# A change to a kernel

A Trainium2 kernel in raw Bass. Each change is traced through the code before it is run; then its result is given, and at the end why.

## The inputs

From the reference program:

~~~python
kernel_name = 'mk_decoder_postln_d2_seqx_r4_bc47c2'
~~~

The reference program's inputs, by name, type and shape:

~~~text
x: float32 [8, 100, 256]
ctx_1024: float32 [8, 361, 256]
mask_Bx1xSxS2_ik1: int32 [8, 1, 100, 361]
L0_attn_Wa_w: float32 [64, 256]
L0_attn_Wa_b: float32 [64]
L0_attn_B_w: float32 [64, 256]
L0_attn_C_w: float32 [256, 64]
L0_attn_D_w: float32 [256, 256]
L0_xattn_Wq: float32 [256, 256]
L0_xattn_bq: float32 [256]
L0_xattn_Wk: float32 [256, 256]
L0_xattn_bk: float32 [256]
L0_xattn_Wv: float32 [256, 256]
L0_xattn_bv: float32 [256]
L0_xattn_Wo: float32 [256, 256]
L0_xattn_bo: float32 [256]
L0_ffn_gate_w: float32 [8, 256]
L0_ffn_expert_w: float32 [8, 256, 256]
L0_ffn_expert_b: float32 [8, 256]
L0_ffn_combine_w: float32 [256, 256]
L1_attn_norm_w: float32 [4, 256]
L1_attn_W_in: float32 [4, 1024, 256]
L1_attn_conv_w: float32 [4, 512, 4]
L1_attn_conv_b: float32 [4, 512]
L1_attn_W_x: float32 [4, 96, 512]
L1_attn_W_dt: float32 [4, 512, 64]
L1_attn_b_dt: float32 [4, 512]
L1_attn_A_log: float32 [4, 512, 16]
L1_attn_D: float32 [4, 512]
L1_attn_W_out: float32 [4, 256, 512]
L1_xattn_Wq: float32 [256, 256]
L1_xattn_bq: float32 [256]
L1_xattn_Wk: float32 [256, 256]
L1_xattn_bk: float32 [256]
L1_xattn_Wv: float32 [256, 256]
L1_xattn_bv: float32 [256]
L1_xattn_Wo: float32 [256, 256]
L1_xattn_bo: float32 [256]
L1_ffn_clip_x: float32 [1]
L1_ffn_clip_down: float32 [1]
L1_ffn_w_gate: float32 [704, 256]
L1_ffn_w_up: float32 [704, 256]
L1_ffn_w_down: float32 [256, 704]
~~~

## The kernel

This version passes the check below. Parts that the changes do not touch are left out, as marked.

~~~python
from contextlib import ExitStack
import concourse.bass as bass
from concourse import mybir
ALU = mybir.AluOpType
ACT = mybir.ActivationFunctionType
F32 = mybir.dt.float32
BF16 = mybir.dt.bfloat16
I32 = mybir.dt.int32
AX = mybir.AxisListType
RMAX = bass.bass_isa.ReduceOp.max
B, S, D = 8, 100, 256
SK = 361
T = B * S
P = 128
KD = D // P
NST = 64
H, DK = 16, 16
KC = 3
SKP = KC * P
E, TOP = 8, 2
NL = 4
DI = 512
CD = DI // P
RK, NS, DC = 64, 16, 4
G = 2
GB = B // G
GT = GB * S
I = 704
IC = 8
IP = I // IC
QMAX = 127.0
LN_EPS = 1e-5
CLIP_EPS = 1e-12
MASKED = -1e30
ROUND = 12582912.0
SET_EXP_LN = 6
SET_EXP_TANH = 0
SET_SILU = 18
SET_SOFTPLUS = 24
SEGMENT = 4
NQ = NS // SEGMENT
QUAD = 4
QUADS = H // QUAD
LAG_A = 4
RING = 5
UNITS = NQ * CD
LAG_R = 2
BX, HS = 3, 4
DVE_C = (0, 1, 2, 4, 6, 10, 11, 12, 14, 15)
RESET = 1e30
SLOWEST = 1e-27
AT = {
    "K": (0, 1),
    "V": (2, 3, 4),
    "Kc": (0, 1),
    "Vc": (2, 3, 4),
    "Q": 6,
    "Qc": 6,
    "C": 4,
    "SM": 5,
    "O": 6,
    "N1": 6,
    "N1e": 8,
    "XT": 9,
    "LG": 10,
    "G": 11,
    "E": (10, 11, 12, 13),
    "M": (11, 12, 13, 14),
    "MT": 16,
    "CM": 17,
    "N2": 17,
    "N2e": 19,
    "1x": 4,
    "1xe": 6,
    "1XT": 7,
    "1XTc": 7,
    "1Q": 9,
    "1Qc": 9,
    "1O": 5,
    "1N": 6,
    "1Ne": 8,
    "1A": 9,
    "1FT": 11,
    "1FTc": 11,
    "pO": 3,
    "vR": 4,
    "aK": 3,
    "aQ": 5,
    "gN": 6,
    "aH": 6,
    "pT": 7,
    "aT": 7,
    "pX": (7, 7, 8, 8, 10, 10, 11, 11),
    "aC": (8, 8, 9, 9),
    "vC": (8, 9),
    "aS": 11,
    "pB": 11,
    "aB": 12,
    "pD": (12, 12, 13, 13),
    "aD": 13,
    "aA": 14,
    "gA": 15,
    "gD": (14, 15, 16, 17),
    "vY": (6, 10, 14, 18),
}
def wait(eng, sem, value):
    if isinstance(value, int) and value <= 0:
        return
    eng.wait_ge(sem, value)
class Steps:
    def __init__(self, eng, sem):
        self.eng, self.sem, self.n = eng, sem, 0
    def mark(self, ins):
        ins.then_inc(self.sem, 1)
        self.n += 1
    def settle(self):
        self.eng.wait_ge(self.sem, self.n)
class Region:
    def __init__(self, tensor, at=0):
        self.t, self.at = tensor, at
    def take(self, *shape, dtype=F32):
        n = 1
# ... lines 123 to 136 left out
def decoder(nc, inp, out):
    ctx = ExitStack()
    with ctx:
        def sem(name):
            return ctx.enter_context(nc.semaphore(name))
        def sb(name, shape, dt=F32):
            return ctx.enter_context(nc.sbuf_tensor(name, shape, dt))
        ps = ctx.enter_context(nc.psum_tensor("ps", [P, 8, 512], F32))
# ... lines 145 to 147 left out
        ident = sb("ident", [P, P])
# ... lines 149 to 157 left out
        WORDS = 45400
# ... lines 159 to 165 left out
        aT = front.take(2, QUAD * KC * S)
# ... lines 167 to 197 left out
        hs = mam.take(HS, SEGMENT * GT)
        delta = mam.take(G, CD, GT)
        dx = mam.take(G, CD, GT)
        xc = mam.take(G, CD, GT)
        sz = mam.take(G, CD, GT)
        y2 = mam.take(CD, GT)
# ... lines 204 to 216 left out
        dgd = tail.take(CD, P)
# ... lines 218 to 236 left out
        bc_dram = nc.dram_tensor("bc_scratch", (G, 2, NS, GT), F32)
# ... lines 238 to 247 left out
        N_CONST = 17
        N_ATTN, N_MOE = 8, 4
        STEPS = range(-H, H * (B + 1) + 6)
        EARLY, REST = STEPS[:5], STEPS[5:]
        def pre(g, at):
            k, r = divmod(g - at, H)
            return (k + 1,) if r == 0 and 0 <= k + 1 < B else ()
        def fin(g, at):
            k, r = divmod(g - at, H)
            return (k - 1,) if r == 0 and 0 <= k - 1 < B else ()
        def has_head(v):
            return 0 <= v < B * H
        def has_quad(n):
            return 0 <= n < B * QUADS
        class Attn:
# ... lines 263 to 316 left out
            def bank(self, b, name):
                return RING + self.place[b, name] % 3
            def full(self, b, name):
                return self.place[b, name] + 1
            def wait_free(self, eng, b, name):
                wait(eng, self.prod_free[self.place[b, name] % 3], self.place[b, name] // 3)
            def wait_read(self, eng, b, name):
                eng.wait_ge(self.prod_free[self.place[b, name] % 3], self.place[b, name] // 3 + 1)
            def freed(self, b, name):
                return self.prod_free[self.place[b, name] % 3]
        attn = [Attn(0), Attn(1)]
        def rows(kc):
            return min(P, SK - kc * P)
        def load_attn(sp, layer):
            for dst, name in ((wq, "Wq"), (wk, "Wk"), (wv, "Wv"), (wo, "Wo"), (bq, "bq"), (bk, "bk")):
                sp.dma_start(dst[:], inp[f"L{layer}_{name}"]).then_inc(ld_attn, 16)
            sp.dma_start(bvb[:, :], inp[f"L{layer}_bv"].to_broadcast([P, D])).then_inc(ld_attn, 16)
            sp.dma_start(bob[:, :], inp[f"L{layer}_bo"].to_broadcast([S, D])).then_inc(ld_attn, 16)
        def load_ctx(sp, a, b, par):
            if b >= 2:
                sp.wait_ge(a.prod_full, a.full(b - 2, "V2"))
            sp.dma_start(ctxT[:, par], inp["ctxT"][b]).then_inc(a.ctx_in[par], 16)
            if a.layer == 1:
                if b >= 2:
                    sp.wait_ge(a.mask_ready, b - 1)
                sp.dma_start(mk[0:S, par], inp["mask"][b]).then_inc(a.ctx_in[par], 16)
        def ctx_rest(sp, a):
            for b in range(2, B):
                load_ctx(sp, a, b, b % 2)
        def step(ins):
            vstep.mark(ins)
            vstep.settle()
        class Norms:
            def __init__(self):
                self.begun = self.rooted = self.ended = 0
        norms = Norms()
        def norm_start(par, z, whole=True):
            V = nc.vector
            st = stat[0:S, par]
            step(V.bn_stats(st[:, 0:6], z))
            V.memset(held[0:1, 0:1], 0.0)
            ins = V.bn_aggr(st[:, 6:8], st[:, 0:6])
            if whole:
                ins.then_inc(n_stat, 1)
                norms.begun += 1
            else:
                vstep.mark(ins)
        def norm_root(pool, par, many=1):
            G_ = nc.gpsimd
# ... lines 366 to 368 left out
            def mark(ins, k):
                ins.then_inc(n_step, 1)
                pool.wait_ge(n_step, 5 * (n - 1) + k)
# ... lines 372 to 378 left out
            G_.tensor_tensor(y, y, t, ALU.mult).then_inc(n_root, 1)
        def norm_end(dve, par, z, dst, done, again=False):
            norms.ended += not again
            st = stat[0:S, par]
            dve.wait_ge(n_root, norms.ended)
            nc.vector.tensor_scalar(dst, z, st[:, 6:7], st[:, 9:10], ALU.subtract, ALU.mult).then_inc(done, 1)
        held = sb("held", [1, 1])
        a_bias = sem("a_bias")
        def table(act, which):
            act.add_instruction(mybir.InstLoadActFuncSet(
                name=nc.get_next_instruction_name(), act_func_set_id=which, engine=mybir.EngineType.Activation))
        def mm(outp, lhsT, rhs, first, last):
            return nc.tensor.matmul(outp, lhsT, rhs, start=first, stop=last)
        def pe_k(pe, a, b, par, c):
            if c == 0:
                half = 8 * (a.layer + 1)
                pe.wait_ge(a.ctx_in[par], half * b + half * (2 - par))
            n = f"K{c}"
            a.wait_free(pe, b, n)
            o = ps[:, a.bank(b, n), 0:SK]
            for k in range(KD):
                last = mm(o, wk[:, k, c * P:(c + 1) * P], ctxT[:, par, k], k == 0, k == KD - 1)
            last.then_inc(a.prod_full, 1)
        def pe_v(pe, a, b, par, kc):
            n = f"V{kc}"
            a.wait_free(pe, b, n)
            o = ps[0:rows(kc), a.bank(b, n), 0:D]
            for k in range(KD):
                last = mm(o, ctxT[:, par, k, kc * P:kc * P + rows(kc)], wv[:, k, :], k == 0, k == KD - 1)
            last.then_inc(a.prod_full, 1)
        def pe_q(pe, a, b, par):
            for c in range(KD):
                n = f"Q{c}"
                a.wait_free(pe, b, n)
                o = ps[:, a.bank(b, n), 0:S]
                for k in range(KD):
                    rhs = (qT_in[:, k, bass.ds(b * S, S)] if a.layer == 0 else x2T[:, par, k * S:(k + 1) * S])
                    last = mm(o, wq[:, k, c * P:(c + 1) * P], rhs, k == 0, k == KD - 1)
                last.then_inc(a.prod_full, 1)
        def head_of(qd, i):
            c, e = divmod(qd, 2)
            return 8 * c + 2 * i + e
        def pe_scores(pe, a, n):
            b, qd = divmod(n, QUADS)
            par = b % 2
            if qd == 0:
                for name in ("K1", "V2", "Q0", "Q1"):
                    a.wait_read(pe, b, name)
                if a.layer == 1:
                    pe.wait_ge(a.mask_ready, b + 1)
            wait(pe, a.exp_ready, n * QUAD)
            for i in range(QUAD):
                r = slice(32 * i, 32 * i + 32)
# ... lines 432 to 436 left out
        def pe_probs(pe, a, n, r):
            b, qd = divmod(n, QUADS)
            name = f"T{qd}{r}"
            a.wait_free(pe, b, name)
            for k in range(QUAD):
                i, kc = divmod(r * QUAD + k, KC)
                if k == 0 or kc == 0:
                    pe.wait_ge(a.prob_ready[i // 2], 2 * n + i % 2 + 1)
                last = nc.tensor.transpose(ps[:, a.bank(b, name), k * S:(k + 1) * S],
                                           es[0:S, (n * QUAD + i) % 8, kc * P:(kc + 1) * P], ident[0:S, 0:S])
            last.then_inc(a.prod_full, 1)
        def pe_values(pe, a, n):
            b, qd = divmod(n, QUADS)
            for r in range(KC):
                a.wait_read(pe, b, f"T{qd}{r}")
            if qd == 0:
                wait(pe, a.cT_ready, b)
            for kc in range(KC):
                for i in range(QUAD):
                    last = mm(ps[32 * i:32 * i + 32, 4, qd * S:(qd + 1) * S],
                              vv[:, b % 2, kc * H + head_of(qd, i), :],
                              aT[:, n % 2, (i * KC + kc) * S:(i * KC + kc + 1) * S], kc == 0, kc == KC - 1)
            last.then_inc(a.av_full, 1)
        def pe_sums(pe, a, b):
            pe.wait_ge(a.cT_ready, b + 1)
            a.wait_free(pe, b, "SM")
            mm(ps[:, a.bank(b, "SM"), 0:4 * S], spread, cT[:, b % 2], True, True).then_inc(a.prod_full, 1)
        def pe_o(pe, a, b, par):
            if a.layer == 0:
                a.wait_read(pe, b, "SM")
            else:
                pe.wait_ge(a.cT_ready, b + 1)
            a.wait_free(pe, b, "O")
            for qd in range(4):
                last = mm(ps[0:S, a.bank(b, "O"), 0:D], cT[:, par, qd * S:(qd + 1) * S], wo[:, qd, :], qd == 0, qd == 3)
            last.then_inc(a.prod_full, 1)
        def pe_turn(pe, a, b, name, src):
            a.wait_free(pe, b, name)
            for k in range(KD):
                last = nc.tensor.transpose(ps[:, a.bank(b, name), k * S:(k + 1) * S], src[:, k * P:(k + 1) * P],
                                           ident[0:S, 0:S])
            last.then_inc(a.prod_full, 1)
        def pe_logits(pe, a, b, par):
            a.wait_read(pe, b, "XT")
            a.wait_free(pe, b, "LG")
            for k in range(KD):
                last = mm(ps[0:S, a.bank(b, "LG"), 0:E], x2T[:, par, k * S:(k + 1) * S], gatew[:, k], k == 0, k == KD - 1)
            last.then_inc(a.prod_full, 1)
        def pe_experts(pe, a, b, par, j):
            n = f"E{j}"
            if b == 0 and j == 0:
                pe.wait_ge(a_bias, 10)
            a.wait_free(pe, b, n)
            o = ps[0:S, a.bank(b, n), :]
            for k in range(KD):
                mm(o, x2T[:, par, k * S:(k + 1) * S], exw[:, k, j * 2 * D:(j + 1) * 2 * D], k == 0, False)
            mm(o, ones3[0:65, :], exb3[0:65, j * 2 * D:(j + 1) * 2 * D], False, True).then_inc(a.prod_full, 1)
        def pe_combine(pe, a, b, par):
            a.wait_read(pe, b, "MT")
            a.wait_free(pe, b, "CM")
            for k in range(KD):
                last = mm(ps[0:S, a.bank(b, "CM"), 0:D], mxT[:, par, k * S:(k + 1) * S], cmw[:, k, :], k == 0, k == KD - 1)
            last.then_inc(a.prod_full, 1)
# ... lines 500 to 549 left out
        def pe_xt(pe, b):
            pe.wait_ge(z1_out, b + 1)
            if b >= 2:
                pe.wait_ge(xt_ready, b - 1)
            elif b == 0:
                pe.wait_ge(h_ready, G)
                pe.wait_ge(consts, N_CONST)
            for k in range(KD):
                last = nc.tensor.transpose(ps[:, 2 + b % 2, k * S:(k + 1) * S], x_tok[:, b, k * P:(k + 1) * P],
                                           ident[0:S, 0:S])
            last.then_inc(xt_full, 1)
        def act_k(act, a, b, par, c):
            n = f"K{c}"
            act.wait_ge(a.prod_full, a.full(b, n))
            if c == 0:
                wait(act, a.s_full, (b - 1) * QUADS)
            nc.scalar.activation(kT[:, par, c], ps[:, a.bank(b, n), 0:SK], ACT.Identity,
                                 bias=bk[:, c:c + 1], scale=1.0).then_inc(a.freed(b, n), 1)
        def act_exp(act, a, v):
            n, i = divmod(v, QUAD)
            act.wait_ge(a.max_ready, 2 * n + i // 2 + 1)
            nc.scalar.activation(es[0:S, v % 8, 0:SK], ps[0:S, i, 0:SK], ACT.Exp,
                                 bias=hstat[0:S, n % 2, 0, i:i + 1], scale=1.0,
                                 accum_out=hstat[0:S, n % 2, 1, i:i + 1]).then_inc(a.exp_ready, 1)
        def act_probs(act, a, n, r):
            b, qd = divmod(n, QUADS)
            name = f"T{qd}{r}"
            act.wait_ge(a.prod_full, a.full(b, name))
            wait(act, a.av_full, n - 1)
            nc.scalar.activation(aT[:, n % 2, r * QUAD * S:(r + 1) * QUAD * S], ps[:, a.bank(b, name), 0:QUAD * S],
                                 ACT.Copy).then_inc(a.freed(b, name), 1)
        def act_turn(act, a, b, name, dst, scale=1.0):
            act.wait_ge(a.prod_full, a.full(b, name))
            nc.scalar.activation(dst, ps[:, a.bank(b, name), 0:KD * S], ACT.Copy, scale=scale).then_inc(a.freed(b, name), 1)
        def act_attn(act, a, steps=STEPS):
            for g in steps:
# ... lines 586 to 596 left out
                if a.layer == 0:
# ... lines 598 to 605 left out
                    for j in range(E // 2):
                        for b in fin(g, AT["E"][j]):
                            act.wait_ge(a.prod_full, a.full(b, f"E{j}"))
                            wait(act, a.so_free, b * 4 + j - 1)
                            nc.scalar.activation(so[0:S, j % 2], ps[0:S, a.bank(b, f"E{j}"), :], ACT.Tanh,
                                                 scale=0.5).then_inc(a.th_ready, 1)
# ... lines 612 to 623 left out
        def act_xt(act, b):
            act.wait_ge(xt_full, b + 1)
            nc.scalar.activation(qT_in[:, :, b * S:(b + 1) * S],
                                 ps[:, 2 + b % 2, 0:KD * S].rearrange("p (k t) -> p k t", k=KD),
                                 ACT.Copy).then_inc(xt_ready, 1)
        def pool_scale(pool, a, n, i, k):
            pool.wait_ge(a.rs_ready, n + 1)
            for j in range(i, i + k):
                e = es[0:S, (n * QUAD + j) % 8, 0:SK]
                rs = hstat[0:S, n % 2, 2, j:j + 1]
                ready = a.prob_ready[j // 2]
                nc.gpsimd.tensor_scalar(e, e, rs, 1.0, ALU.mult, ALU.mult).then_inc(ready, 1)
# ... lines 636 to 652 left out
        def pool_bias_parts(pool):
            G_ = nc.gpsimd
            def cast(n, r0, r1):
                G_.tensor_scalar(exb3[r0:r1, :], exb[r0:r1, :], 1.0, 1.0, ALU.mult, ALU.mult).then_inc(a_bias, 1)
                pool.wait_ge(a_bias, n)
            def left(n, r0, r1):
                G_.tensor_tensor(exb[r0:r1, :], exb[r0:r1, :], exb3[r0:r1, :], ALU.subtract).then_inc(a_bias, 1)
                pool.wait_ge(a_bias, n)
# ... lines 661 to 672 left out
        def pool_front(pool):
            for b in range(B):
                norm_root(pool, b % 2)
            pool.wait_ge(ld_attn, 16 * N_ATTN)
            for b in range(B):
                pool.wait_ge(xt_full, b + 1)
                nc.gpsimd.tensor_tensor(x_tok[:, b, :], x_tok[:, b, :], bob[:, :], ALU.add).then_inc(xo_ready, 1)
            pool_bias_parts(pool)
            pool_attn(pool, attn[0])
            mam_pool(pool)
            attn1_pool(pool)
            ffn_pool(pool)
        def dve_v(dve, a, b, par, kc):
            n = f"V{kc}"
            r = rows(kc)
            dve.wait_ge(a.prod_full, a.full(b, n))
            if kc == 0:
                wait(dve, a.av_full, (b - 1) * QUADS)
            nc.vector.tensor_tensor(vv[0:r, par, kc * H:(kc + 1) * H, 0:DK],
                                    ps[0:r, a.bank(b, n), 0:D].rearrange("p (h d) -> p h d", h=H),
                                    bvb[0:r, :].rearrange("p (h d) -> p h d", h=H), ALU.add).then_inc(a.freed(b, n), 1)
        def dve_q(dve, a, b, par):
            for c in range(KD):
                n = f"Q{c}"
                dve.wait_ge(a.prod_full, a.full(b, n))
                nc.vector.scalar_tensor_tensor(
                    qm[:, par, 2 * c:2 * c + 2],
                    ps[:, a.bank(b, n), 0:S].rearrange("p (o t) -> p o t", o=1).to_broadcast([P, 2, S]), bq[:, c:c + 1],
                    head_rows[:, :].rearrange("p (h o) -> p h o", o=1).to_broadcast([P, 2, S]), ALU.add,
                    ALU.mult).then_inc(a.freed(b, n), 1)
# ... lines 703 to 716 left out
        def dve_max(dve, a, n):
            dve.wait_ge(a.s_full, n + 1)
            for i in (0, 2):
                nc.vector.tensor_reduce(hstat[0:S, n % 2, 0, i:i + 2], ps[0:S, i:i + 2, 0:SK], AX.X, ALU.max,
                                        negate=True).then_inc(a.max_ready, 1)
        def dve_quad(dve, a, g):
            n, i = divmod(g, QUAD)
            if i == 0 and has_quad(n - 1):
                if a.layer == 0:
                    dve_scale(dve, a, n - 1, 2, 2)
                else:
                    dve_scale(dve, a, n - 1, 0, 4)
            if i == 0 and has_quad(n):
                dve_max(dve, a, n)
            if i == 2 and a.layer == 0 and has_quad(n):
                dve_scale(dve, a, n, 0, 2)
        def dve_sums(dve, a, b):
            dve.wait_ge(a.prod_full, a.full(b, "SM"))
            c = cT[:, b % 2]
            nc.vector.scalar_tensor_tensor(c, ps[:, a.bank(b, "SM"), 0:4 * S], 2.0, c, ALU.add,
                                           ALU.mult).then_inc(a.freed(b, "SM"), 1)
# ... lines 738 to 768 left out
        def dve_resid(dve, a, b):
            z = zt[0:S, b % 2]
            dve.wait_ge(a.prod_full, a.full(b, "O"))
            if a.layer == 1:
                dve.wait_ge(xo2, b + 1)
            nc.vector.tensor_tensor(z, ps[0:S, a.bank(b, "O"), 0:D], x_tok[:, b, :],
                                    ALU.add).then_inc(a.freed(b, "O"), 1)
            a.wait_read(dve, b, "O")
            norm_start(b % 2, z)
        def dve_attn(dve, a, steps=STEPS):
            V = nc.vector
            for g in steps:
# ... lines 781 to 787 left out
                if a.layer == 0:
# ... lines 789 to 796 left out
                    for b in fin(g, AT["LG"]):
                        dve.wait_ge(a.prod_full, a.full(b, "LG"))
                        V.tensor_reduce(stat[0:S, b % 2, 12:13], ps[0:S, a.bank(b, "LG"), 0:E], AX.X, ALU.max,
                                        negate=True).then_inc(a.lg_ready, 1)
                    for b in fin(g, AT["G"]):
                        dve_gates(dve, a, b, b % 2)
# ... lines 803 to 816 left out
                else:
# ... lines 818 to 834 left out
                    if g == H * (B - 1) + 10:
                        step(V.memset(onesf[:, :], 1.0))
                        vstep.mark(V.tensor_scalar(dgs[:, 0], ident[:, :], sd[:, 0:1], None, ALU.mult))
                        V.tensor_scalar(dgs[:, 1], ident[:, :], sd[:, 1:2], None, ALU.mult).then_inc(f_diag, 1)
                    for b in fin(g, AT["1A"]):
                        dve.wait_ge(a.x_ready, b + 1)
# ... lines 841 to 851 left out
        m_exp, m_bx, m_scan, m_cmd, m_cmp, m_red = (sem(n) for n in (
            "m_exp", "m_bx", "m_scan", "m_cmd", "m_cmp", "m_red"))
        m_skip, m_y2, m_zero = sem("m_skip"), sem("m_y2"), sem("m_zero")
        ROUNDS = G * NL
        PREP = ["T0", "T1"] + [f"X{e}" for e in range(2 * CD)] + ["DB"] + [f"D{c}" for c in range(CD)]
        ORDER = [(0, n) for n in PREP]
        for r in range(ROUNDS):
            if r:
                ORDER += [(r - 1, "O0"), (r - 1, "O1")]
            if r + 1 < ROUNDS:
                ORDER += [(r + 1, n) for n in PREP]
        ORDER += [(ROUNDS - 1, "O0"), (ROUNDS - 1, "O1")]
        place = {k: i for i, k in enumerate(ORDER)}
        def p_bank(m, n):
            return 6 + place[m, n] % 2
        def p_full(eng, m, n):
            eng.wait_ge(m_full, place[m, n] + 1)
        def p_free(eng, m, n):
            wait(eng, m_free[place[m, n] % 2], place[m, n] // 2)
        def p_read(eng, m, n):
            eng.wait_ge(m_free[place[m, n] % 2], place[m, n] // 2 + 1)
        def p_done(m, n):
            return m_free[place[m, n] % 2]
        def out_read_wait(eng, m):
            p_read(eng, m, "O0")
            p_read(eng, m, "O1")
        def on_dve(u):
            return u % UNITS in DVE_C
        def dve_halves(unit, half):
            full, u = divmod(unit, UNITS)
            n = full * len(DVE_C) + sum(1 for k in DVE_C if k < u)
            return 2 * n + (half + 1 if on_dve(u) else 0)
        def pool_units(unit):
            return unit + 1 - dve_halves(unit, 1) // 2
        def wait_c(eng, unit):
            if on_dve(unit):
                eng.wait_ge(m_cmd, dve_halves(unit, 1))
            else:
                eng.wait_ge(m_cmp, pool_units(unit))
        def half_at(k):
            return (k % 2) * 1024
        def sp_weights(sp, l):
            sp.dma_start(w_in, inp["w_in"][l]).then_inc(ld_w, 16)
            sp.dma_start(w_x, inp["w_x"][l]).then_inc(ld_w, 16)
            sp.dma_start(w_dt[0:RK, :], inp["w_dt"][l]).then_inc(ld_w, 16)
            sp.dma_start(small, inp["small"][l]).then_inc(ld_w, 16)
            sp.dma_start(dsk[:, l % 2], inp["dsk"][l]).then_inc(ld_w, 16)
        def sp_outputs(sp, l):
            sp.dma_start(w_out, inp["w_out"][l]).then_inc(ld_wo, 16)
        def sp_rows_out(sp, m, g):
            p_read(sp, m, "DB")
            sp.dma_start(bc_dram[g].rearrange("a r t -> (a r) t"), dbc[RK:RK + 2 * NS, :]).then_inc(m_bcout, 16)
            sp.wait_ge(m_bcout, 16 * m + 16)
        def sp_rows_in(sp, m, g, nq):
            last = UNITS * (m - 1) + UNITS - NQ + nq
            if m:
                sp.wait_ge(m_bx, last + 1)
                wait_c(sp, last)
            for which, dst in ((0, bbc), (1, cbc)):
                src = bc_dram[g, which, nq * SEGMENT:(nq + 1) * SEGMENT, :].rearrange("(o r) t -> o (r t)", o=1)
                sp.dma_start(dst[:, nq], src.to_broadcast([P, SEGMENT * GT])).then_inc(m_bcin[nq], 16)
# ... lines 913 to 933 left out
        def pm_turn(pe, m):
            pe.wait_ge(m_h, m + 1)
            for k in range(KD):
                p_free(pe, m, f"T{k}")
                for b in range(GB):
                    last = nc.tensor.transpose(ps[:, p_bank(m, f"T{k}"), b * S:(b + 1) * S],
                                               htok[0:S, b, k * P:(k + 1) * P], ident[0:S, 0:S])
                last.then_inc(m_full, 1)
        def pm_in(pe, m, e):
            if e == 0:
                pe.wait_ge(ld_w, 80 * (m // G + 1))
                p_read(pe, m, "T0")
                p_read(pe, m, "T1")
            n = f"X{e}"
            p_free(pe, m, n)
            for k in range(KD):
                last = mm(ps[:, p_bank(m, n), 0:GT], w_in[:, k, e * P:(e + 1) * P], hT[:, k], k == 0, k == KD - 1)
            last.then_inc(m_full, 1)
        def pm_dbc(pe, m):
            pe.wait_ge(m_xc, m + 1)
            p_free(pe, m, "DB")
            for c in range(CD):
                last = mm(ps[0:RK + 2 * NS, p_bank(m, "DB"), 0:GT], w_x[:, c, :], xc[:, m % G, c], c == 0, c == CD - 1)
            last.then_inc(m_full, 1)
        def pm_dt(pe, m, c):
            if c == 0:
                p_read(pe, m, "DB")
            n = f"D{c}"
            p_free(pe, m, n)
            mm(ps[:, p_bank(m, n), 0:GT], w_dt[0:RK, c * P:(c + 1) * P], dbc[0:RK, :], True, True).then_inc(m_full, 1)
        def pm_reduce(pe, unit):
            m, u = divmod(unit, UNITS)
            c, nq = divmod(u, NQ)
            if nq == 0:
                wait(pe, m_y2, CD * m + c - 1)
            wait_c(pe, unit)
            for j in range(SEGMENT):
                last = mm(ps[:, 4 + c % 2, 0:GT], ident[:, :], hs[:, unit % HS, j * GT:(j + 1) * GT],
                          nq == 0 and j == 0, False)
            if nq == NQ - 1:
                pe.wait_ge(m_skip, m // G + 1)
                last = mm(ps[:, 4 + c % 2, 0:GT], dgd[:, c], xc[:, m % G, c], False, True)
            last.then_inc(m_red, 1)
        def pm_out(pe, m):
            pe.wait_ge(ld_wo, 16 * (m // G + 1))
            pe.wait_ge(m_y2, CD * (m + 1))
            for h in range(2):
                n = f"O{h}"
                p_free(pe, m, n)
                for b in (2 * h, 2 * h + 1):
                    for c in range(CD):
                        last = mm(ps[0:S, p_bank(m, n), (b % 2) * D:(b % 2 + 1) * D], y2[:, c, b * S:(b + 1) * S],
                                  w_out[:, c, :], c == 0, c == CD - 1)
                last.then_inc(m_full, 1)
        def mam_pe(pe):
            pm_turn(pe, 0)
            for e in range(2 * CD):
                pm_in(pe, 0, e)
            pm_dbc(pe, 0)
            for c in range(CD):
                pm_dt(pe, 0, c)
            for m in range(ROUNDS):
                for u in range(UNITS):
                    if m and u == AT["pO"]:
                        pm_out(pe, m - 1)
                    if m + 1 < ROUNDS:
                        if u == AT["pT"]:
                            pm_turn(pe, m + 1)
                        for e in range(2 * CD):
                            if u == AT["pX"][e]:
                                pm_in(pe, m + 1, e)
                        if u == AT["pB"]:
# ... lines 1006 to 1016 left out
        def am_square(act, m, g):
            if m < 2:
                act.wait_ge(attn[0].out_ready, B)
            else:
                out_read_wait(act, m - 2)
            for b in range(GB):
                astep.mark(nc.scalar.activation(htok[0:S, b], xm[:, g * GB + b, :], ACT.Square,
                                                accum_out=msq[0:S, b:b + 1]))
            astep.settle()
            astep.mark(nc.scalar.activation(msq[0:S, 4:8], msq[0:S, 0:4], ACT.Ln, bias=cst[0:S, 0:1], scale=1.0 / D))
            astep.settle()
            nc.scalar.activation(msq[0:S, 8:12], msq[0:S, 4:8], ACT.Exp, scale=-0.5).then_inc(m_rs, 1)
        def am_scale(act, m, g):
            act.wait_ge(m_rstd, 5 * m + 5)
            for b in range(GB):
                last = nc.scalar.activation(htok[0:S, b], xm[:, g * GB + b, :], ACT.Identity, scale=nrm4[0:S, b:b + 1])
            last.then_inc(m_h, 1)
        def am_turned(act, m):
            act.wait_ge(ld_w, 80 * (m // G + 1))
            for k in range(KD):
                n = f"T{k}"
                p_full(act, m, n)
                nc.scalar.activation(hT[:, k], ps[:, p_bank(m, n), 0:GT], ACT.Identity,
                                     scale=nw[:, k:k + 1]).then_inc(p_done(m, n), 1)
        def am_conv(act, m, g, c):
            n = f"X{c}"
            p_full(act, m, n)
            nc.scalar.activation(xc[:, g, c], ps[:, p_bank(m, n), 0:GT], ACT.Identity, bias=cvb[:, c:c + 1],
                                 scale=cvw[:, DC * c + DC - 1:DC * c + DC]).then_inc(m_acc, 1)
        def am_silu(act, m, g):
            for c in range(CD):
                p_read(act, m, f"X{c}")
            nc.scalar.activation(xc[:, g], xc[:, g], ACT.Silu).then_inc(m_xc, 1)
            for c in range(CD):
                n = f"X{CD + c}"
                p_full(act, m, n)
                nc.scalar.activation(sz[:, g, c], ps[:, p_bank(m, n), 0:GT], ACT.Silu).then_inc(p_done(m, n), 1)
        def am_dbc(act, m):
            p_full(act, m, "DB")
            wait(act, m_bcout, 16 * m)
            nc.scalar.activation(dbc[0:RK + 2 * NS, :], ps[0:RK + 2 * NS, p_bank(m, "DB"), 0:GT],
                                 ACT.Copy).then_inc(p_done(m, "DB"), 1)
        def am_soft(act, m, g, c):
            n = f"D{c}"
            p_full(act, m, n)
            nc.scalar.activation(delta[:, g, c], ps[:, p_bank(m, n), 0:GT], ACT.Softplus, bias=bdt[:, c:c + 1],
                                 scale=1.0).then_inc(p_done(m, n), 1)
        def am_rates(act, l):
            act.wait_ge(ld_w, 80 * (l + 1))
            nc.scalar.activation(aneg[:, l % 2], alog, ACT.Exp).then_inc(m_alog, 1)
        def am_skip(act, m, l):
            act.wait_ge(ld_w, 80 * (l + 1))
            wait(act, m_red, UNITS * m)
            for c in range(CD):
                last = nc.scalar.activation(dgd[:, c], ident[:, :], ACT.Identity, scale=dsk[:, l % 2, c:c + 1])
            last.then_inc(m_skip, 1)
        def am_unit(act, unit):
            m, u = divmod(unit, UNITS)
            c, nq = divmod(u, NQ)
            l, g = divmod(m, G)
            if nq == 0:
                act.wait_ge(m_first, CD * m + c + 1)
                if c == 0 and g == 0:
                    act.wait_ge(m_aneg, l + 1)
            for h in range(2):
                k = 2 * unit + h
                if unit:
                    if on_dve(unit - 1):
                        act.wait_ge(m_cmd, dve_halves(unit - 1, h))
                    else:
                        act.wait_ge(m_scan, k - 1)
                for j in range(2):
                    n = c * NS + nq * SEGMENT + 2 * h + j
                    last = nc.scalar.activation(psf[:, half_at(k) + j * GT:half_at(k) + (j + 1) * GT],
                                                delta[:, g, c], ACT.Exp, scale=aneg[:, l % 2, n:n + 1])
                last.then_inc(m_exp, 1)
        def mam_act(act):
            act.wait_ge(attn[0].out_ready, B)
            table(act, SET_EXP_LN)
            am_square(act, 0, 0)
            am_rates(act, 0)
            am_scale(act, 0, 0)
            am_turned(act, 0)
            for c in range(CD):
                am_conv(act, 0, 0, c)
            table(act, SET_SILU)
            am_silu(act, 0, 0)
            table(act, SET_EXP_LN)
            am_dbc(act, 0)
# ... lines 1106 to 1108 left out
            table(act, SET_EXP_LN)
            for m in range(ROUNDS):
                l, g = divmod(m, G)
                ng = 1 - g
                for u in range(UNITS):
                    am_unit(act, UNITS * m + u)
                    if u == AT["aK"] and g == 0:
                        am_skip(act, m, l)
                    if m + 1 == ROUNDS:
# ... lines 1118 to 1138 left out
                    if u == AT["aA"] and g == 1:
                        am_rates(act, l + 1)
        def gm_rstd(pool, m):
            s = msq[0:S]
            t, r0, tmp = s[:, 12:16], s[:, 8:12], s[:, 16:20]
            pool.wait_ge(m_rs, m + 1)
            nc.gpsimd.tensor_scalar(t, s[:, 0:4], 1.0 / D, LN_EPS, ALU.mult, ALU.add).then_inc(m_rstd, 1)
            nc.gpsimd.tensor_tensor(tmp, r0, r0, ALU.mult).then_inc(m_rstd, 1)
            pool.wait_ge(m_rstd, 5 * m + 2)
            nc.gpsimd.tensor_tensor(tmp, t, tmp, ALU.mult).then_inc(m_rstd, 1)
            pool.wait_ge(m_rstd, 5 * m + 3)
            nc.gpsimd.tensor_scalar(tmp, tmp, -0.5, 1.5, ALU.mult, ALU.add).then_inc(m_rstd, 1)
            pool.wait_ge(m_rstd, 5 * m + 4)
            nc.gpsimd.tensor_tensor(nrm4[0:S, :], r0, tmp, ALU.mult).then_inc(m_rstd, 1)
        def gm_rates(pool, l):
            pool.wait_ge(m_alog, l + 1)
            nc.gpsimd.tensor_scalar(aneg[:, l % 2], aneg[:, l % 2], -1.0, -SLOWEST, ALU.mult, ALU.min).then_inc(m_aneg, 1)
        def gm_delta(pool, m, g, c):
            p_read(pool, m, f"D{c}")
            nc.gpsimd.tensor_tensor(dx[:, g, c], delta[:, g, c], xc[:, g, c], ALU.mult).then_inc(m_dx, 1)
            pool.wait_ge(m_dx, CD * m + c + 1)
            nc.gpsimd.memset(delta[:, g, c].rearrange("p (b t) -> p b t", b=GB)[:, :, 0:1], RESET).then_inc(m_first, 1)
        def gm_bx(pool, unit):
            m, u = divmod(unit, UNITS)
            c, nq = divmod(u, NQ)
            if c == 0:
                pool.wait_ge(m_bcin[nq], 32 * (m + 1))
            wait(pool, m_scan, 2 * (unit - BX + 1))
            nc.gpsimd.tensor_tensor(
                bx[:, unit % BX].rearrange("p (j t) -> p j t", j=SEGMENT),
                bbc[:, nq].rearrange("p (j t) -> p j t", j=SEGMENT),
                dx[:, m % G, c].rearrange("p (o t) -> p o t", o=1).to_broadcast([P, SEGMENT, GT]),
                ALU.mult).then_inc(m_bx, 1)
        def gm_c(pool, unit):
            nq = unit % NQ
            pool.wait_ge(m_scan, 2 * unit + 2)
            h = hs[:, unit % HS]
            nc.gpsimd.tensor_tensor(h, h, cbc[:, nq], ALU.mult).then_inc(m_cmp, 1)
        def mam_pool(pool):
            pool.wait_ge(attn[0].out_ready, B)
            gm_rstd(pool, 0)
            gm_rates(pool, 0)
            for c in range(CD):
                gm_delta(pool, 0, 0, c)
            gm_bx(pool, 0)
            for m in range(ROUNDS):
                l, g = divmod(m, G)
                for u in range(UNITS):
                    unit = UNITS * m + u
                    if m:
                        for c in range(CD):
                            if u == AT["gD"][c] - UNITS:
                                gm_delta(pool, m, g, c)
                    if m + 1 < ROUNDS:
                        if u == AT["gN"]:
                            gm_rstd(pool, m + 1)
                        if u == AT["gA"] and g == 1:
                            gm_rates(pool, l + 1)
                        for c in range(CD):
                            if u == AT["gD"][c]:
                                gm_delta(pool, m + 1, 1 - g, c)
                    if unit + 1 < UNITS * ROUNDS:
                        gm_bx(pool, unit + 1)
                    if not on_dve(u):
                        gm_c(pool, unit)
        def vm_conv(dve, m, g, c0):
            dve.wait_ge(m_acc, CD * m + c0 + 2)
            for s in range(1, DC):
                for c in (c0, c0 + 1):
                    n = f"X{c}"
                    a3 = xc[:, g, c].rearrange("p (b t) -> p b t", b=GB)[:, :, s:S]
                    x3 = ps[:, p_bank(m, n), 0:GT].rearrange("p (b t) -> p b t", b=GB)[:, :, 0:S - s]
                    k = DC * c + DC - 1 - s
                    ins = nc.vector.scalar_tensor_tensor(a3, x3, cvw[:, k:k + 1], a3, ALU.mult, ALU.add)
                    if s < DC - 1:
                        vstep.mark(ins)
                    else:
                        ins.then_inc(p_done(m, n), 1)
                if s < DC - 1:
                    vstep.settle()
        def vm_unit(dve, unit):
            nq = unit % NQ
            wait(dve, m_red, unit - HS + 1)
            dve.wait_ge(m_bx, unit + 1)
            for h in range(2):
                k = 2 * unit + h
                w = slice(h * 2 * GT, (h + 1) * 2 * GT)
                a = psf[:, half_at(k):half_at(k) + 2 * GT]
                y = hs[:, unit % HS, w]
                dve.wait_ge(m_exp, k + 1)
                if on_dve(unit):
                    nc.vector.tensor_tensor_scan(a, a, bx[:, unit % BX, w], 0.0, ALU.mult, ALU.add).then_inc(m_scan, 1)
                    dve.wait_ge(m_scan, k + 1)
                    nc.vector.tensor_tensor(y, a, cbc[:, nq, w], ALU.mult).then_inc(m_cmd, 1)
                else:
                    nc.vector.tensor_tensor_scan(y, a, bx[:, unit % BX, w], 0.0, ALU.mult, ALU.add).then_inc(m_scan, 1)
        def vm_y(dve, m, c):
            l, g = divmod(m, G)
            if c == 0:
                p_read(dve, m, "X6")
                p_read(dve, m, "X7")
                if m:
                    p_full(dve, m - 1, "O1")
            dve.wait_ge(m_red, UNITS * m + NQ * (c + 1))
            nc.vector.tensor_tensor(y2[:, c], ps[:, 4 + c % 2, 0:GT], sz[:, g, c], ALU.mult).then_inc(m_y2, 1)
        def vm_resid(dve, m, g):
            for b in range(GB):
                n = f"O{b // 2}"
                p_full(dve, m, n)
                x = xm[:, g * GB + b, :]
                ins = nc.vector.tensor_tensor(x, x, ps[0:S, p_bank(m, n), (b % 2) * D:(b % 2 + 1) * D], ALU.add)
                if b % 2:
                    ins.then_inc(p_done(m, n), 1)
        def mam_dve(dve):
            dve.wait_ge(attn[0].out_ready, B)
            vm_conv(dve, 0, 0, 0)
            vm_conv(dve, 0, 0, 2)
            for m in range(ROUNDS):
                g = m % G
                ng = 1 - g
                for u in range(UNITS):
                    vm_unit(dve, UNITS * m + u)
                    for c in range(CD):
                        if u == AT["vY"][c]:
                            vm_y(dve, m, c)
                        if m and u == AT["vY"][c] - UNITS:
                            vm_y(dve, m - 1, c)
                    if m and u == AT["vR"]:
                        vm_resid(dve, m - 1, ng)
                    if m + 1 < ROUNDS:
                        for k in range(2):
                            if u == AT["vC"][k]:
                                vm_conv(dve, m + 1, ng, 2 * k)
            vm_y(dve, ROUNDS - 1, CD - 1)
# ... lines 1273 to 1275 left out
        def attn1_sync(sp):
            a = attn[1]
            out_read_wait(sp, ROUNDS - 1)
            for b in range(2):
                load_ctx(sp, a, b, b)
# ... lines 1281 to 1289 left out
        def attn1_pe(pe):
            a = attn[1]
            pe.wait_ge(ld_attn, 2 * 16 * N_ATTN)
            out_read_wait(pe, ROUNDS - 1)
            pe_attn(pe, a)
        def attn1_act(act):
            act_attn(act, attn[1])
        def attn1_pool(pool):
            a = attn[1]
            out_read_wait(pool, ROUNDS - 1)
            nc.gpsimd.memset(es[:, :, :], 0.0).then_inc(m_zero, 1)
            nc.gpsimd.memset(vv[:, :, :, :], 0.0).then_inc(m_zero, 1)
            pool_attn(pool, a)
        def dve_mask(dve, a, b, par):
            dve.wait_ge(a.ctx_in[par], 16 * b + 16 * (2 - par))
            v = vm[0:S, par]
            vstep.mark(nc.vector.tensor_scalar(v, mk[0:S, par], 0.0, None, ALU.is_equal))
            vstep.settle()
            vstep.mark(nc.vector.tensor_reduce(anyv[0:S, 2 + par:3 + par], v, AX.X, ALU.min))
            vstep.settle()
            vstep.mark(nc.vector.tensor_scalar(anyv[0:S, par:par + 1], anyv[0:S, 2 + par:3 + par], -1.0, 1.0,
                                               ALU.mult, ALU.add))
            nc.vector.tensor_scalar(mb[0:S, par, 0:SK], v, MASKED, None, ALU.mult).then_inc(a.mask_ready, 1)
            dve.wait_ge(a.mask_ready, b + 1)
        def attn1_dve(dve):
            a = attn[1]
            dve.wait_ge(m_zero, 2)
            dve_attn(dve, a)
# ... lines 1318 to 1324 left out
        FU = G * IC
# ... lines 1326 to 1352 left out
        def pe_peak(pe, k):
            pe.wait_ge(f_amax, k + 1)
            nc.tensor.transpose(ps[0:1, 7, 0:P], amx_in[:, k:k + 1], ident[:, :]).then_inc(f_turned, 1)
            pe.wait_ge(f_top, k + 1)
            mm(ps[:, 7, P:P + 1], ones_row[:, :], top[:, k:k + 1], True, True).then_inc(f_amaxed, 1)
        def ffn_pe(pe):
            pe.wait_ge(attn[1].out_ready, B)
# ... lines 1360 to 1366 left out
            for n in range(FU):
                g, c = divmod(n, IC)
                if c == 0:
                    pe.wait_ge(f_xq, g + 1)
                wait(pe, f_sil, n - 1)
                wait(pe, f_h, n - 1)
                for w, bank in ((wgT, n % 2), (wuT, 2 + n % 2)):
                    for k in range(KD):
# ... lines 1375 to 1378 left out
            for b in range(B):
                if b % GB == 0:
                    pe.wait_ge(f_hq, IC * (b // GB + 1))
                wait(pe, f_z, b - 1)
                for c in range(IC):
                    last = mm(ps[0:S, 4 + b % 2, 0:D], hq[0:IP, c, b * S:(b + 1) * S], wdT[0:IP, c, :],
                              c == 0, c == IC - 1)
                last.then_inc(f_down, 1)
        def act_ffn_weights(act):
            for j in range(4):
                act.wait_ge(f_wt, j + 1)
                w = (wgT, wuT)[j // 2]
                nc.scalar.activation(w[:, j % 2], ps[:, j, :].bitcast(BF16)[:, 0:I], ACT.Copy).then_inc(f_wtc, 1)
            for half in range(2):
                act.wait_ge(f_wt, 5 + half)
                nc.scalar.activation(wdT[0:IP, 4 * half:4 * half + 4].rearrange("p c d -> p (c d)"),
                                     ps[0:IP, half, :].bitcast(BF16), ACT.Copy).then_inc(f_wtc, 1)
        def ffn_act(act):
# ... lines 1397 to 1404 left out
            for n in range(FU):
                act.wait_ge(f_gu, n + 1)
                wait(act, f_h, n - 1)
                nc.scalar.activation(sil[0:IP, n % 2], ps[0:IP, n % 2, 0:GT], ACT.Silu,
                                     scale=sg[:, n % IC:n % IC + 1]).then_inc(f_sil, 1)
# ... lines 1410 to 1415 left out
        def ffn_pool(pool):
            for n in range(FU):
                g, c = divmod(n, IC)
                t = slice(g * GT, (g + 1) * GT)
                pool.wait_ge(f_r1, n + 1)
                nc.gpsimd.tensor_scalar(hh[0:IP, c, t], hh[0:IP, c, t], ROUND + QMAX, ROUND - QMAX - 1, ALU.min,
                                        ALU.max).then_inc(f_r2, 1)
            for p in range(B // 2):
                norm_root(pool, 2 * (p % 2), 2)
        def quantise_weight(dve, part):
            V = nc.vector
# ... lines 1427 to 1442 left out
        def dve_peak(dve, k):
            dve.wait_ge(f_turned, k + 1)
            nc.vector.tensor_reduce(top[:, k:k + 1], ps[0:1, 7, 0:P], AX.X, ALU.max).then_inc(f_top, 1)
        def activation_scale(dve, k, scale, inv):
            dve.wait_ge(f_amaxed, k + 1)
            dve.wait_ge(f_sig, 1)
            step(nc.vector.scalar_tensor_tensor(scale, ps[:, 7, P:P + 1], 1.0 / QMAX, clip[:, k:k + 1], ALU.mult,
                                                ALU.mult))
            step(nc.vector.reciprocal(inv, scale))
        def ffn_dve(dve):
            V = nc.vector
# ... lines 1454 to 1484 left out
            for b in range(B):
                z = zs[b % 4]
                dve.wait_ge(f_down, b + 1)
                wait(dve, f_out, b - 3)
                V.tensor_tensor(z, ps[0:S, 4 + b % 2, 0:D], sdb[0:S, :], ALU.mult).then_inc(f_z, 1)
                dve.wait_ge(f_z, b + 1)
# ... lines 1491 to 1497 left out
        def ffn_out(dve, b):
            if b >= 4:
                dve.wait_ge(f_stored[b % 4], 16 * (b // 4))
            norm_end(dve, b % 4, zs[b % 4], fo[0:S, b % 4], f_out, b % 2 == 1)
# ... lines 1502 to 1519 left out
        def _(pe):
# ... lines 1521 to 1527 left out
            for b in range(B):
# ... lines 1529 to 1536 left out
                pe.wait_ge(h_ready, b // GB + 1)
                mm(o, hst[0:NST, t], cw_[0:NST, :], False, True).then_inc(y_full, 1)
                if b >= 2:
                    pe_xt(pe, b - 2)
# ... lines 1541 to 1574 left out
        def _(pool):
            z = nc.gpsimd.memset
            z(ident[:, :], 0.0).then_inc(pool_steps, 1)
            z(identb[:, :], 0.0).then_inc(pool_steps, 1)
            z(ltri, 0.0).then_inc(pool_steps, 1)
# ... lines 1580 to 1608 left out
        def _(dve):
# ... lines 1610 to 1618 left out
            for b in range(B):
                z = zt[0:S, b % 2]
                dve.wait_ge(y_full, b + 1)
                wait(dve, z1_out, b - 1)
                nc.vector.tensor_tensor(z, ps[0:S, b % 2, 0:D], x_tok[:, b, :], ALU.add).then_inc(z1_ready, 1)
                dve.wait_ge(z1_ready, b + 1)
# ... lines 1625 to 1635 left out
def kernel(**inputs):
# ... lines 1637 to 1640 left out
    def chunked(w):
        return w.reshape(w.shape[0] // P, P, -1).transpose(1, 0, 2)
    def per_row(v):
        v = v.reshape(v.shape[:-1] + (v.shape[-1] // P, P))
        return np.moveaxis(v, -1, 0)
    def heads_padded(w):
        o = np.zeros((4, 32, 2, 2, D), w.dtype)
        o[:, :DK] = w.reshape(2, 4, 2, DK, D).transpose(1, 3, 0, 2, 4)
        return o.reshape(P, 4, D)
# ... lines 1650 to 1686 left out
    for name, v in lay.items():
        v = np.ascontiguousarray(v)
        arrays[f"in_{name}"] = v
        aps[name] = nc.dram_tensor(f"in_{name}", v.shape, mybir.dt.from_np(v.dtype), kind="ExternalInput").ap()
    out = nc.dram_tensor("out_0", (B, S, D), F32, kind="ExternalOutput").ap()
# ... lines 1692 to 1695 left out
~~~

## The check

Each version is built for the chip and then run in the instruction-level simulator with its race detector on. The run must end, and the outputs must be finite and agree with the reference within bounds. A version can fail by a data race, a semaphore race, a deadlock, NaN or inf, wrong values, a read of memory that it has not written, or a refusal by the build. The simulator fills memory that was never written with NaN and refuses most reads of bytes that still belong to an earlier tile.

## Change 1, to the kernel above

~~~diff
--- before.py
+++ after.py
@@ -46,7 +46,7 @@
 UNITS = NQ * CD
 LAG_R = 2
 BX, HS = 3, 4
-DVE_C = (0, 1, 2, 4, 6, 10, 11, 12, 14, 15)
+DVE_C = (0, 1, 3, 4, 6, 7, 11, 12, 14, 15)
 RESET = 1e30
 SLOWEST = 1e-27
 AT = {
@@ -82,26 +82,26 @@
     "1A": 9,
     "1FT": 11,
     "1FTc": 11,
-    "pO": 3,
-    "vR": 4,
+    "pO": 2,
+    "vR": 3,
     "aK": 3,
-    "aQ": 5,
-    "gN": 6,
-    "aH": 6,
-    "pT": 7,
-    "aT": 7,
-    "pX": (7, 7, 8, 8, 10, 10, 11, 11),
-    "aC": (8, 8, 9, 9),
-    "vC": (8, 9),
-    "aS": 11,
+    "aQ": 4,
+    "gN": 5,
+    "aH": 5,
+    "pT": 6,
+    "aT": 6,
+    "pX": (7, 7, 9, 9, 10, 10, 11, 11),
+    "aC": (7, 7, 8, 8),
+    "vC": (7, 8),
+    "aS": 10,
     "pB": 11,
-    "aB": 12,
-    "pD": (12, 12, 13, 13),
-    "aD": 13,
+    "aB": 11,
+    "pD": (12, 12, 12, 12),
+    "aD": 12,
     "aA": 14,
     "gA": 15,
-    "gD": (14, 15, 16, 17),
-    "vY": (6, 10, 14, 18),
+    "gD": (13, 14, 15, 16),
+    "vY": (4, 8, 12, 16),
 }
 def wait(eng, sem, value):
     if isinstance(value, int) and value <= 0:
@@ -889,7 +889,7 @@
             else:
                 eng.wait_ge(m_cmp, pool_units(unit))
         def half_at(k):
-            return (k % 2) * 1024
+            return (k % 3) * 2 * GT
         def sp_weights(sp, l):
             sp.dma_start(w_in, inp["w_in"][l]).then_inc(ld_w, 16)
             sp.dma_start(w_x, inp["w_x"][l]).then_inc(ld_w, 16)
@@ -965,14 +965,14 @@
             m, u = divmod(unit, UNITS)
             c, nq = divmod(u, NQ)
             if nq == 0:
-                wait(pe, m_y2, CD * m + c - 1)
+                wait(pe, m_y2, CD * m + c)
             wait_c(pe, unit)
             for j in range(SEGMENT):
-                last = mm(ps[:, 4 + c % 2, 0:GT], ident[:, :], hs[:, unit % HS, j * GT:(j + 1) * GT],
+                last = mm(ps[:, 5, 0:GT], ident[:, :], hs[:, unit % HS, j * GT:(j + 1) * GT],
                           nq == 0 and j == 0, False)
             if nq == NQ - 1:
                 pe.wait_ge(m_skip, m // G + 1)
-                last = mm(ps[:, 4 + c % 2, 0:GT], dgd[:, c], xc[:, m % G, c], False, True)
+                last = mm(ps[:, 5, 0:GT], dgd[:, c], xc[:, m % G, c], False, True)
             last.then_inc(m_red, 1)
         def pm_out(pe, m):
             pe.wait_ge(ld_wo, 16 * (m // G + 1))
@@ -1043,14 +1043,18 @@
             p_full(act, m, n)
             nc.scalar.activation(xc[:, g, c], ps[:, p_bank(m, n), 0:GT], ACT.Identity, bias=cvb[:, c:c + 1],
                                  scale=cvw[:, DC * c + DC - 1:DC * c + DC]).then_inc(m_acc, 1)
+        def am_gate(act, m, g, c):
+            n = f"X{CD + c}"
+            p_full(act, m, n)
+            nc.scalar.activation(sz[:, g, c], ps[:, p_bank(m, n), 0:GT], ACT.Silu).then_inc(p_done(m, n), 1)
         def am_silu(act, m, g):
+            for c in (0, 1):
+                am_gate(act, m, g, c)
             for c in range(CD):
                 p_read(act, m, f"X{c}")
             nc.scalar.activation(xc[:, g], xc[:, g], ACT.Silu).then_inc(m_xc, 1)
-            for c in range(CD):
-                n = f"X{CD + c}"
-                p_full(act, m, n)
-                nc.scalar.activation(sz[:, g, c], ps[:, p_bank(m, n), 0:GT], ACT.Silu).then_inc(p_done(m, n), 1)
+            for c in (2, 3):
+                am_gate(act, m, g, c)
         def am_dbc(act, m):
             p_full(act, m, "DB")
             wait(act, m_bcout, 16 * m)
@@ -1080,11 +1084,11 @@
                     act.wait_ge(m_aneg, l + 1)
             for h in range(2):
                 k = 2 * unit + h
-                if unit:
-                    if on_dve(unit - 1):
-                        act.wait_ge(m_cmd, dve_halves(unit - 1, h))
+                if k >= 3:
+                    if on_dve((k - 3) // 2):
+                        act.wait_ge(m_cmd, dve_halves((k - 3) // 2, (k - 3) % 2))
                     else:
-                        act.wait_ge(m_scan, k - 1)
+                        act.wait_ge(m_scan, k - 2)
                 for j in range(2):
                     n = c * NS + nq * SEGMENT + 2 * h + j
                     last = nc.scalar.activation(psf[:, half_at(k) + j * GT:half_at(k) + (j + 1) * GT],
@@ -1190,8 +1194,6 @@
                             if u == AT["gD"][c] - UNITS:
                                 gm_delta(pool, m, g, c)
                     if m + 1 < ROUNDS:
-                        if u == AT["gN"]:
-                            gm_rstd(pool, m + 1)
                         if u == AT["gA"] and g == 1:
                             gm_rates(pool, l + 1)
                         for c in range(CD):
@@ -1199,6 +1201,8 @@
                                 gm_delta(pool, m + 1, 1 - g, c)
                     if unit + 1 < UNITS * ROUNDS:
                         gm_bx(pool, unit + 1)
+                    if m + 1 < ROUNDS and u == AT["gN"]:
+                        gm_rstd(pool, m + 1)
                     if not on_dve(u):
                         gm_c(pool, unit)
         def vm_conv(dve, m, g, c0):
@@ -1240,7 +1244,7 @@
                 if m:
                     p_full(dve, m - 1, "O1")
             dve.wait_ge(m_red, UNITS * m + NQ * (c + 1))
-            nc.vector.tensor_tensor(y2[:, c], ps[:, 4 + c % 2, 0:GT], sz[:, g, c], ALU.mult).then_inc(m_y2, 1)
+            nc.vector.tensor_tensor(y2[:, c], ps[:, 5, 0:GT], sz[:, g, c], ALU.mult).then_inc(m_y2, 1)
         def vm_resid(dve, m, g):
             for b in range(GB):
                 n = f"O{b // 2}"
~~~

### Trace

1. Hunks in order.
   - `DVE_C`: units 2 and 10 move to Pool, 3 and 7 move to Vector.
   - `AT`: new slots for the Mamba loop; `vY` becomes (4, 8, 12, 16).
   - `half_at`: from `(k % 2) * 1024` to `(k % 3) * 2 * GT`, in `psf` (PSUM).
   - `pm_reduce`: accumulates in bank 5 only and waits `m_y2` one higher.
   - `am_silu`: gates X4 and X5 come before the xc Silu, X6 and X7 after it.
   - `am_unit`: waits on half k-3 instead of k-2.
   - `mam_pool`: `gm_rstd` goes behind `gm_bx`.
   - `vm_y`: reads bank 5.

2. `DVE_C`. The count stays 10, so `dve_halves` still advances by 20 per round. Unit 3: Vector units before it are 0 and 1, so its halves reach 5 and 6. Unit 2 goes to `m_cmp`: `pool_units(2)` = 3 - 4//2 = 1. Could a reload of `cbc[:, 2]` overtake Pool's read for unit 10, since `wait_c(14)` looks at `m_cmd`? `vm_unit(14)` first waits `m_red` >= 11, which needs unit 10 reduced, which needs its `m_cmp`. Ordered.

3. `half_at`, sizes. GB = 4, so GT = 400 and each half is 800 fp32. Starts are 0, 800 and 1600, with the end at 2400. A bank holds 512 fp32, so five banks (2560) are required. Is `psf` that wide? Its definition is among the lines left out, so no verdict is taken from it.

4. Reuse of a slot in `am_unit`. k = 0, 1, 2 go without a wait into three distinct slots. k = 3 returns to 0: unit 0 is on Vector, `dve_halves(0, 0)` = 1, so the first multiply that reads `a` has ended. k = 7 reuses half 4 (unit 2, now Pool): `m_scan` >= 5 means scans 0 to 4 are done, and a scan with output in `hs` is the last reader there. k = 25 reuses half 22, unit 11 half 0, by `m_cmd`. The last half, 255, waits for 252, unit 126, u = 14, on Vector. By bytes the ring is right.

5. The same slots by bank. Half 0 is columns 0-799: banks 0 and 1. Half 1 is 800-1599: banks 1, 2 and 3. Half 2 is 1600-2399: banks 3 and 4. Before, the starts were 0 and 1024, giving banks 0-1 and 2-3 with none shared. Now bank 1 carries columns 512-799 of half 0 and 800-1023 of half 1; bank 3 is split at 1600.
   Is an order kept between Scalar's write of half 1 and Vector's work on half 0? Scalar finishes half 0 with `last.then_inc(m_exp, 1)`. Vector passes `dve.wait_ge(m_exp, k + 1)` with k = 0 and starts `tensor_tensor_scan(a, a, ...)` over columns 0-799, reading and writing banks 0 and 1. For k = 1 Scalar tests `if k >= 3`, false, and has no wait at all; its first activation writes columns 800-1199, which begins in bank 1. Nothing separates the two.

6. The steady state has the same opening. For k = 10 Scalar waits only for half 7, while Vector may be in half 9. Half 9 sits in slot 0 (banks 0, 1) and half 10 in slot 1 (banks 1, 2, 3). The wait for k-3 never covers k-1, the adjacent slot. The old wait also did not cover k-1, but the 1024 spacing kept those banks apart. The Trainium skill's "PSUM — Partial Sum Buffer" says any pairing of two different engines on one bank and quadrant at once collides, even at disjoint columns, without arbitration: an error is raised, and reads can return wrong data. All 128 partitions are used, so no quadrant difference helps.

7. Bank 5 for the sums. Round 0: c = 0 waits for 0. c = 1 (u = 4) waits `m_y2` >= 1, from `vm_y(0)` after `vm_unit(4)`, which needs `m_red` >= 4. `vm_unit(4)` itself needs only `m_red` >= 1. No circle. In the next round c = 0 waits for 4(m), given by `vm_y(m-1, 3)` at u = 0, since 16 - 16 = 0; the last round has the explicit call at the end. PE writes and Vector reads of bank 5 alternate.

8. Retimed output. The deferred `vm_y` at u = 0 comes before `pO` = 2 and `vR` = 3. `pm_out(m-1)` waits `m_y2` >= 4m, then `vm_y(m, 0)` at 4 waits for O1 to be full, so `y2` is not overwritten early. The call that places `pm_reduce` is left out; `LAG_R = 2` suggests its distance but is not used as proof.

9. Retimed preparation. Scalar squares at 4 after `out_read_wait`, Pool roots at 5, Scalar scales at 5, PE turns at 6. X0 and X1 come at 7, with conv 0 on Vector at 7. X2 and X3 come at 9 on PE, while Scalar waits for them at 8. Does Scalar's stop at 8 strand PE? X2 needs X0 released by `vm_conv` at 7, whose exponentials precede the stop. X4 needs X2 released by conv 2 at 8, fed by `am_conv` at 8. The four D products at 12 use two banks: D2 waits for D0's `am_soft`, also at 12 on Scalar, which needs only D0. No cycle is visible in the printed lines.

10. `am_silu`. X6 needs X4's bank, and gate 0 now releases it before the xc Silu, so the release is earlier than before. `p_read` for X0 to X3 still precedes `activation(xc[:, g], ...)`. `vm_y` with c = 0 still waits for X6 and X7, the last gates. `sz` of the other group was read before `pm_out(m-1)`, whose results the square at 4 waits for.

11. `gm_rstd` behind `gm_bx(unit + 1)` at u = 5: bx(6) waits `m_scan` >= 8 in round 0, units 0-3, all independent of the root. `gm_delta` at 13 to 16: slot 16 falls to u = 0 of the next round, ahead of c = 3's first use. It closes.

12. Weighing. Semaphore counts, slot reuse by bytes, bank 5 and the new schedule hold as far as printed. What stays open is step 5: Scalar's write of one half and Vector's scan of its neighbour share bank 1 or 3 with no wait between, from the first unit on. The forecast is a PSUM bank conflict reported as a race. The reservation is whether the detector compares banks or only bytes; by bytes the ranges are disjoint. The width of `psf` is a lesser unknown.

Verdict before the run: it fails with a data race (chance of passing: 42 in 100).

### Result

The version failed with a data race.

~~~text
PsumBankConflict: PSUM bank conflict (core 0): DVE READ(ps) and the earlier Activation WRITE(ps) both use PSUM bank 1, partitions 0-31, and nothing orders them: the earlier instruction is Activation instruction #344 and engine DVE is only synchronized with Activation instructions through #343.
Prior Instruction I-6416 : ACT Activation out=[dt.float32@ps_set+800:[[4096, 128], [1, 400]]] in=[dt.float32@arena_set+24000:[[45400, 128], [1, 400]], 0, dt.float32@arena_set+44684:[[45400, 128], [1, 1]], 0] func=ActivationFunctionType.Exp 
Current Instruction I-10913 : DVE TensorScalarPtr wait:S[m_exp]>=1 out=[dt.float32@ps_set:[[4096, 128], [1, 800]]] in=[dt.float32@ps_set:[[4096, 128], [1, 800]], 0, dt.float32@arena_set+12800:[[45400, 128], [1, 800]]] op0=AluOpType.mult reverse0=False op1=AluOpType.add reverse1=False apply_transpose=False is_tensor_scalar_addr=False is_scalar_tensor_tensor=True is_tensor_tensor_scan=True negate_second_output=False  update:S[m_scan]++1
~~~

## Trying a fix

Step 5 found this fault: Scalar's #344 writes columns 800-1199 of half 1, in bank 1, while Vector's scan over columns 0-799 is ordered only through #343, by `m_exp`. Three separate halves need six banks, and 5 to 7 are taken. The repair restores the 1024 spacing and the k-2 wait.

~~~diff
--- before.py
+++ after.py
@@ -890,5 +890,5 @@
                 eng.wait_ge(m_cmp, pool_units(unit))
         def half_at(k):
-            return (k % 3) * 2 * GT
+            return (k % 2) * 1024
         def sp_weights(sp, l):
             sp.dma_start(w_in, inp["w_in"][l]).then_inc(ld_w, 16)
@@ -1085,9 +1085,9 @@
             for h in range(2):
                 k = 2 * unit + h
-                if k >= 3:
-                    if on_dve((k - 3) // 2):
-                        act.wait_ge(m_cmd, dve_halves((k - 3) // 2, (k - 3) % 2))
+                if unit:
+                    if on_dve(unit - 1):
+                        act.wait_ge(m_cmd, dve_halves(unit - 1, h))
                     else:
-                        act.wait_ge(m_scan, k - 2)
+                        act.wait_ge(m_scan, k - 1)
                 for j in range(2):
                     n = c * NS + nq * SEGMENT + 2 * h + j
~~~

Adjacent halves now use banks 0-1 and 2-3, and a slot is rewritten only after its last Vector reader. The tighter wait adds no circle: the k-3 wait already required half 0 of the previous unit, and half 1 needs only exponentials already issued. The new slots, the Silu order and the single sum bank stay. The risk is a second fault in the retimed schedule, partly in left-out lines, though the printed waits close. Chance of passing: 77 in 100.

The patched version passed the check.

The run confirms the restored two-slot ring with the new slots, the Silu order and sums in bank 5, all together; the patched version was not run on a chip. The patch cures the fault, since neighbouring halves share no bank. It gives up the third slot and the k-3 lead. Bank 5 alone for the sums stays, so PE still waits for `vm_y` of the previous c, though the halves no longer reach bank 4. The forecast leaned on left-out lines in part, as it said.

## Why change 1 failed

The deciding rule is in the message and in the Trainium skill's page "PSUM — Partial Sum Buffer": two engines in one bank and quadrant need an order even at disjoint columns. Before the change no wait stood between neighbouring halves either; the 1024 spacing, a whole number of 512-column banks, protected them.

By that page a chip would be harmed too when the accesses overlap in time: PSUM_COLLISION is raised, colliding reads mostly get wrong data and colliding writes can be dropped. Not run on a chip.

The trace in hindsight. Step 5 decided it, and step 6 rightly extends it to the steady state. The result settles the doubt in step 12: the checker compares banks, since disjoint columns were still refused. It also shows `ps` with 4096 words per partition, so the underlying tensor is wide enough for step 3; the width of `psf` itself is not printed. Step 8 left the place of the `pm_reduce` call open, as it is not printed. The retimed slots and the new `DVE_C` of steps 2 and 8 to 11 also stand in the patched version, and so does step 7's single bank 5, so these parts pass together under the k-2 wait. Under the k-3 wait no run shows them beyond the failure.

To carry over. When a PSUM ring is repacked so that slots no longer begin on bank boundaries, list the banks of each slot and check that waits order the accesses of different engines to any two slots that share a bank and quadrant, beyond the reuse of the same slot.
